# A change to a kernel

A Trainium2 kernel in raw Bass. Each change is traced through the code before it is run; then its result is given, and at the end why.

## The inputs

From the reference program:

~~~python
kernel_name = 'mk_seq_postln_d1_jaxref_r4_7e9052'
~~~

The reference program's inputs, by name, type and shape:

~~~text
L0_attn_x: float32 [8, 1024, 256]
L0_attn_Wq: float32 [256, 256]
L0_attn_bq: float32 [256]
L0_attn_Wk: float32 [256, 256]
L0_attn_bk: float32 [256]
L0_attn_Wv: float32 [256, 256]
L0_attn_bv: float32 [256]
L0_attn_Wo: float32 [256, 256]
L0_attn_bo: float32 [256]
L0_attn_gamma: float32 [256]
L0_attn_beta: float32 [256]
L0_ffn_w_gate: float32 [704, 256]
L0_ffn_w_up: float32 [704, 256]
L0_ffn_w_down: float32 [256, 704]
~~~

## The kernel

This version passes the check below. Parts that the changes do not touch are left out, as marked.

~~~python
from contextlib import ExitStack
import concourse.bass as bass
from concourse import mybir
F32 = mybir.dt.float32
F32R = mybir.dt.float32r
F16 = mybir.dt.float16
BF16 = mybir.dt.bfloat16
U16 = mybir.dt.uint16
ALU = mybir.AluOpType
ACT = mybir.ActivationFunctionType
AX = mybir.AxisListType
P = 128
BLK = 16
HD = 16
WIDE = 4 * HD
# ... lines 16 to 22 left out
def after(eng, sem, count):
    if count > 0:
        eng.wait_ge(sem, count)
def build(nc, x, Wq, bq, Wk, bk, Wv, bv, Wo, bo, gamma, beta, w_gate, w_up, w_down, out):
    B, S, D = x.shape
    I = w_gate.shape[0]
    KT = D // P
    TPB = S // P
    T = B * TPB
    NP = T // 2
    PPB = TPB // 2
    LAG = 4
    VW = D + I
    VB, VC = VW // BLK, 8
    XC = D // P
    HC = VC - XC
# ... lines 39 to 45 left out
    GC = P // BLK
    s_turned = nc.dram_tensor("scales_scratch", (GC, VC, P), F32, kind="Internal").ap()
    with ExitStack() as ctx:
        def sb(name, shape, dt=F32):
            return ctx.enter_context(nc.sbuf_tensor(name, shape, dt))
        def sem(name):
            return ctx.enter_context(nc.semaphore(name))
        resid = sb("resid", [P, T, D])
# ... lines 54 to 67 left out
        mhalf, mone, eps_k, upper = (sb(n, [P, 1]) for n in ("mhalf", "mone", "eps_k", "upper"))
# ... lines 69 to 105 left out
        vqc = [words(o, VC * P // 2) for o in (8947, 9587)]
# ... lines 107 to 112 left out
        end = T * D
# ... lines 114 to 121 left out
        wam, wsn, ws14, winv = (lnbuf[:, i * NB:(i + 1) * NB] for i in range(4))
        rows_st = lnbuf[0:2, 4 * NB:4 * NB + D + P]
        def halves(y):
            return y.bitcast(BF16).rearrange("p (n two) -> p n two", two=2)[:, :, 1]
        def blocks(a):
            return a.rearrange("p (g e) -> p g e", e=BLK)
        def each(a):
            return a.unsqueeze(2).broadcast_to([P, a.shape[1], BLK])
        def lines(a):
            return a.rearrange("p (r c) -> p r c", c=RW)
        xT_hi, xT_lo = (a[:, :].rearrange("p (k n) -> p k n", k=KT) for a in (actT_hi, actT_lo))
        vT_hi, vT_lo = (a[:, :].rearrange("p (s c n) -> p s c n", s=2, c=VC) for a in (actT_hi, actT_lo))
        def f32(a):
            return a.bitcast(F32)
        x_again, xs_again, rows_again = (resid[:, a:b, :] for a, b in ((4, 6), (6, 10), (10, 12)))
        xs_again = xs_again.rearrange("p (j k) d -> p j k d", j=2)
        BY_DMA = 12
        codes = wo_sb[:, :, :].rearrange("p k d -> p (k d)").bitcast(U16).rearrange("p (c n) -> p c n", c=VC)
        s_each = resid[:, 0:4, :].rearrange("p t d -> p (t d)").rearrange("p (c n) -> p c n", c=VC)
# ... lines 141 to 148 stand in the diff
        G_BANK, U_BANK, GU_BANK, T_BANK, AT_BANK, DN_BANK = 6, 7, 0, 4, 2, (3, 1)
        wk_in, wv_in, wq_in, wffn_in, rows_in, bv_in, bq_in, xb_in, late_in = (
            sem(n) for n in ("wk_in", "wv_in", "wq_in", "wffn_in", "rows_in", "bv_in", "bq_in", "xb_in", "late_in"))
        consts_set, small_set, cols_set, mask_s = sem("consts_set"), sem("small_set"), sem("cols_set"), sem("mask")
        watt_hi, watt_lo = sem("watt_hi"), sem("watt_lo")
        rows_zero, rows_st_s, rows_hi_s, rows_lo_s, rows_s = sem("rows_zero"), sem("rows_whole"), sem("rows_hi"), sem("rows_lo"), sem("rows_done")
        w_amax, w_nudged, w_scale_s, w_scaled, w_f16, w_half, w_rounded, w_deq = (
            sem(n) for n in ("w_amax", "w_nudged", "w_scales", "w_scaled", "w_f16", "w_half", "w_rounded", "w_deq"))
        wT_ps, wT_hi, wT_lo, wd_top, wd_low_copied = (
            sem(n) for n in ("wT_ps", "wT_hi", "wT_lo", "wd_top", "wd_low_copied"))
        x_in = [sem(f"x_in{i}") for i in range(PPB)]
        xT_ps, xT_hi_s, xT_lo_s = sem("xT_ps"), sem("xT_hi_done"), sem("xT_lo_done")
        kv_ps, k_exp, k_feat, v_s, k_sq, k_ssq, k_se, k_log, k_seed = (
            sem(n) for n in ("kv_ps", "k_exp", "k_feat", "v_done", "k_sq", "k_ssq", "k_se", "k_log", "k_seed"))
        nw_a, nw_b, nw_c, k_norm, k_hat = (sem(n) for n in ("newton_a", "newton_b", "newton_c", "k_norm", "k_hat"))
        kv_acc, kvt_s, mo_ps, mo_sb = sem("kv_acc"), sem("kvt_done"), sem("mo_ps"), sem("mo_sb")
        q_ps, q_r, q_e, q_feat = sem("q_ps"), sem("q_relu"), sem("q_exp"), sem("q_feat")
        xb_s = sem("x_plus_done")
        xs_out = [sem(f"xs_out{i}") for i in range(2)]
        xs_late_out, upper_zero, upper_set = sem("xs_late_out"), sem("upper_zero"), sem("upper_set")
        rows_again_in, x_again_in, xb_again, xs_again_out = (
            sem(n) for n in ("rows_again_in", "x_again_in", "xb_again", "xs_again_out"))
        xs_in = [sem(f"xs_in{i}") for i in range(2)]
        o_ps, y1_s, st_s, agg_s, ve_s, nm_s, pow_s, root_s, z1_s, zg_s, w1_s, x1_s, mv_set = (
            sem(n) for n in ("o_ps", "y1_done", "st_done", "aggregated", "ve_done", "nmean_done", "pow_done", "roots_done",
# ... lines 174 to 182 stand in the diff
        GU_TILES = 2 * I // P
        DW = KT * I
        NCH = NW // CW
        CH = [(c * CW, (c + 1) * CW) for c in range(NCH)]
        WG = []
        for n in range(KT):
            for k0, k1 in ((0, 4), (4, 6)):
                cols = [n * I + k * P for k in range(k0, k1)]
                WG.append((cols, wd_hi[:, k0:k1, n * P:(n + 1) * P], wd_lo[:, k0:k1, n * P:(n + 1) * P]))
        for i0, i1 in ((0, 4), (4, 8), (8, GU_TILES)):
            for k in range(KT):
                cols = [DW + i * D + k * P for i in range(i0, i1)]
                WG.append((cols, wgu_hi[:, k, i0 * P:i1 * P], wgu_lo[:, k, i0 * P:i1 * P]))
        CHUNK_STEP = [2, 4, 6, 8, 10, 12, 14, 16, 18, 19, 20]
        assert len(CHUNK_STEP) == NCH
        WG_STEP = {}
        for g, (cols, _, _) in enumerate(WG):
            ready = max([CHUNK_STEP[(max(cols) + P - 1) // CW] + 4] + [step + 1 for step in WG_STEP])
            WG_STEP[ready + (ready % PPB == 2)] = g
# ... lines 202 to 204 left out
        def wg_view(g):
            cols, hi, _ = WG[g]
            v = ps[:, wg_bank(g), 0:len(cols) * P]
            return v if len(hi.shape) == 2 else v.rearrange("p (k n) -> p k n", n=P)
        def wg_chunks(g):
            return (max(WG[g][0]) + P - 1) // CW + 1
        def chunk_at(step):
            return CHUNK_STEP.index(step) if step in CHUNK_STEP else None
        def there(t):
            return 0 <= t < T
        def pair(p):
            return 0 <= p < NP
        def joint(n):
            return there(n) or there(n - LAG)
        def by_dma(n):
            return joint(n) and n >= BY_DMA and (n - BY_DMA) % 2 == 0
        def earlier_by_dma(n):
            return max(0, (min(n, T + LAG) - BY_DMA + 1) // 2)
        def turned_on_pe(n):
            return n + 1 - earlier_by_dma(n + 1)
        def columns(n):
# ... lines 226 to 235 stand in the diff
            return p - 1 if p <= MERGE else p
        def mo_bank(b):
            return Q_BANK if b < B - 1 else KV_BANK + 1
        def at_bank(u):
            return T_BANK + u % 2 if u < 8 else (AT_BANK, T_BANK + 1)[u % 2] if u < 12 else AT_BANK
        def at_read(u):
            return u - 1 if u <= 12 else u
        def aggregated(t):
            return sum(min(max(c, 0), T) for c in (t + 9, t + 7, t - 4))
        def rooted(t):
            return t + 8
        FIRST, LAST = -9, T + 5
        SHIFT = 6
        MERGE = NP - 8
        TAIL = 12
        DEFER = NP - 4
        X_AGAIN = {17 + 6 * i: DEFER + i for i in range(NP - DEFER)}
        def x_biases_free(eng, p):
            eng.wait_ge(x_in[p % PPB], 16 * (p // PPB + 1))
# ... lines 255 to 260 left out
        def _(sp):
# ... lines 262 to 277 left out
            whole, part = I // P, I % P
            sp.dma_start(wraw[:, 0:DW].rearrange("p (n c) -> p n c", n=KT),
                         w_down.rearrange("(n p) c -> p n c", p=P)).then_inc(wffn_in, 16)
            sp.dma_start(gu[:, 0:whole, :], w_gate[0:whole * P, :].rearrange("(i p) d -> p i d", p=P)).then_inc(wffn_in, 16)
            sp.dma_start(gu[0:part, whole, :], w_gate[whole * P:I, :]).then_inc(wffn_in, 16)
            sp.dma_start(gu[part:P, whole, :], w_up[0:P - part, :]).then_inc(wffn_in, 16)
            sp.dma_start(gu[:, whole + 1:GU_TILES, :],
                         w_up[P - part:I, :].rearrange("(i p) d -> p i d", p=P)).then_inc(wffn_in, 16)
            def first(p):
                if p < DEFER:
                    sp.wait_ge(xb_s, 2 * p + 2)
                if p < MERGE:
                    sp.dma_start(x_plus[p], xs[:, p % 2, :, :, :].rearrange("p j k d -> p (j k d)")).then_inc(xs_out[p % 2], 16)
                elif p < DEFER:
                    sp.dma_start(x_plus[p], xs_late.rearrange("p j k d -> p (j k d)")).then_inc(xs_late_out, 16)
                if p + PPB < NP:
                    sp.wait_ge(xT_ps, p + 1)
                    load_x(p + PPB)
                if p in WG_STEP and WG_STEP[p] == 2 * KT - 1:
# ... lines 297 to 302 stand in the diff
                        sp.dma_start(rows_again[:, k, :], row.partition_broadcast(P)).then_inc(rows_again_in, 16)
                if t in X_AGAIN:
                    p = X_AGAIN[t]
                    b, r = p // PPB, p % PPB
                    after(sp, xb_again, 2 * (p - DEFER))
                    sp.dma_start(x_again.rearrange("p j d -> p (j d)"), x_rows[b * P:(b + 1) * P, 2 * r * D:(2 * r + 2) * D]).then_inc(x_again_in, 16)
                if t - 4 in X_AGAIN:
                    p = X_AGAIN[t - 4]
                    sp.wait_ge(xb_again, 2 * (p - DEFER) + 2)
                    sp.dma_start(x_plus[p], xs_again.rearrange("p j k d -> p (j k d)")).then_inc(xs_again_out, 16)
                if (t + 9) % 2 == 0 and pair((t + 9) // 2):
                    q = (t + 9) // 2
                    after(sp, w1_s, 2 * q - 2)
                    if q == MERGE:
                        sp.wait_ge(xs_late_out, 16 * (DEFER - MERGE))
                    if q == DEFER:
                        sp.wait_ge(xs_again_out, 16 * (NP - DEFER))
                    sp.dma_start(xs[:, q % 2, :, :, :].rearrange("p j k d -> p (j k d)"), x_plus[q]).then_inc(xs_in[q % 2], 16)
                if t % 2 == 0 and pair((t - 8) // 2):
                    r = (t - 8) // 2
# ... lines 323 to 330 stand in the diff
                sp.wait_ge(round_s, n + 1)
                sp.wait_ge(deq_s, n - 1)
                sp.dma_start_transpose(codes, vqc[n % 2].bitcast(U16)).then_inc(codes_in, 16)
            def repeat_scales(n):
                i = earlier_by_dma(n)
                sp.wait_ge(sT_s, i + 1)
                after(sp, s_each_in, 16 * i)
                whole = (VC - 1) * GC
                sp.dma_start(s_turned[:, 0:VC - 1, :].rearrange("g c t -> c g t"), sT[0:whole, :]).then_inc(sT_out, 16)
                half = GC // 2
                for k in range(2):
                    sp.dma_start(s_turned[k * half:(k + 1) * half, VC - 1, :],
                                 sT[whole:whole + half, :]).then_inc(sT_out, 16)
                sp.wait_ge(sT_out, 3 * 16 * (i + 1))
                if i == 0:
                    sp.wait_ge(r3_s, 4)
                sp.wait_ge(deq_s, n - 1)
                sp.dma_start(s_each.rearrange("p c n -> p (c n)"),
                             s_turned.rearrange("g c t -> g (c t)").unsqueeze(1).broadcast_to(
                                 [GC, BLK, VC * P])).then_inc(s_each_in, 16)
# ... lines 351 to 363 left out
        def _(pe):
            def split_product(dst, stat, mov, n, ended=True, shared=False):
                for k in range(n):
# ... lines 367 to 369 left out
                    last = nc.tensor.matmul(dst, sh, mh, start=False, stop=(ended and k == n - 1), skip_group_check=shared)
                return last
            def x_transpose(p):
# ... lines 373 to 375 left out
                for k in range(KT):
                    for jj in range(2):
                        last = nc.tensor.transpose(ps[:, X_BANK, (2 * k + jj) * P:(2 * k + jj + 1) * P],
                                                   xin[:, 2 * r + jj, k * P:(k + 1) * P], ident[:, :])
                last.then_inc(xT_ps, 1)
            def kv_project(p):
# ... lines 382 to 384 left out
                for jj in range(2):
                    bank = kv_banks(p) + jj
                    c = slice((p % PPB) * 2 * P + jj * P, (p % PPB) * 2 * P + (jj + 1) * P)
                    split_product(ps[:, bank, :], lambda k: (xT_hi[:, k, c], xT_lo[:, k, c]),
                                  lambda k: (wkv_hi[:, k, :], wkv_lo[:, k, :]), KT, ended=False, shared=True)
                    last = nc.tensor.matmul(ps[:, bank, 0:D], rows[:, D:], rows[:, 0:D], start=False, stop=True,
                                            skip_group_check=True)
                last.then_inc(kv_ps, 1)
            def kv_accumulate(p):
# ... lines 394 to 397 left out
                for jj in range(2):
                    for m in range(KT):
                        for g in range(P // WIDE):
                            c = m * P + g * WIDE
                            last = nc.tensor.matmul(ps[g * WIDE:(g + 1) * WIDE, KV_ACC, m * WIDE:(m + 1) * WIDE],
# ... lines 403 to 407 left out
                last.then_inc(kv_acc, 1)
            def q_project(u):
# ... lines 410 to 417 left out
                split_product(ps[:, Q_BANK + m, :],
                              lambda k: (wq_hi[:, k, m * P:(m + 1) * P], wq_lo[:, k, m * P:(m + 1) * P]),
                              lambda k: (xT_hi[:, k, c], xT_lo[:, k, c]), KT).then_inc(q_ps, 1)
            def kv_out(b):
# ... lines 422 to 429 left out
                for m in range(KT):
                    last = nc.tensor.matmul(ps[:, mo_bank(b), m * D:(m + 1) * D], kvt[:, m, :], wo_sb[:, m, :],
                                            start=True, stop=True)
                last.then_inc(mo_ps, 1)
            def weights_turn(g):
                pe.wait_ge(w_deq, wg_chunks(g))
                pe.wait_ge(q_feat, WG_PAIR[g] - 1)
                for i, c in enumerate(WG[g][0]):
                    last = nc.tensor.transpose(ps[:, wg_bank(g), i * P:(i + 1) * P], wraw[:, c:c + P], ident[:, :])
                last.then_inc(wT_ps, 1)
# ... lines 440 to 462 left out
            def attend(u):
# ... lines 464 to 472 left out
                for m in range(KT):
                    last = nc.tensor.matmul(ps[:, at_bank(u), 0:D], resid[:, u, m * P:(m + 1) * P], mo[:, u // TPB, m, :],
                                            start=(m == 0), stop=(m == KT - 1))
                last.then_inc(o_ps, 1)
            def gate_up(t, part):
                s = t % 2
                if part < 2:
                    if t == 0:
                        pe.wait_ge(q_feat, NP - 1 + part)
                    after(pe, h_s, 2 * t - 1)
                    c = slice(part * I, part * I + G0)
                    split_product(ps[:, (G_BANK, U_BANK)[part], :], lambda k: (vT_hi[:, s, k, :], vT_lo[:, s, k, :]),
                                  lambda k: (wgu_hi[:, k, c], wgu_lo[:, k, c]), KT).then_inc(gu_ps, 1)
                else:
                    after(pe, h_s, 2 * t)
                    tails = [w[:, :, :].rearrange("p k (w c) -> p k w c", w=2)[:, :, :, G0:I] for w in (wgu_hi, wgu_lo)]
                    split_product(ps[:, GU_BANK, 0:2 * G1].rearrange("p (w c) -> p w c", w=2),
                                  lambda k: (vT_hi[:, s, k, :], vT_lo[:, s, k, :]),
                                  lambda k: (tails[0][:, k, :, :], tails[1][:, k, :, :]), KT).then_inc(gu_ps, 1)
            def turn(n):
                c0, c1 = chunks(n)
                if n == 0:
                    pe.wait_ge(y1_s, 7)
# ... lines 496 to 502 stand in the diff
                last.then_inc(vT_ps, 1)
            def scales_turn(n):
                pe.wait_ge(scale_s, n + 1)
                pe.wait_ge(r3_s, n - 7)
# ... lines 507 to 512 stand in the diff
                if t == 0:
                    pe.wait_ge(wd_top, 1)
                    pe.wait_ge(mo_sb, B)
                dst = ps[:, DN_BANK[t % 2], 0:D]
                split_product(dst, lambda k: (vT_hi[:, s, XC + k, :], vT_lo[:, s, XC + k, :]),
                              lambda k: (wd_hi[:, k, :], wd_lo[:, k, :]), HC - 1, ended=False)
# ... lines 519 to 527 stand in the diff
                    turn(t + 1)
                if there(t):
                    gate_up(t, 2)
                if joint(t + 1) and t >= SHIFT and not by_dma(t + 1):
                    turn(t + 1)
                if by_dma(t + 3):
                    scales_turn(t + 3)
                if there(t + 9):
                    attend(t + 9)
                if there(t - LAG):
                    down(t - LAG)
            def warm_up(n):
                for i in range(n):
                    nc.tensor.transpose(ps[:, Q_BANK + 1, i % 4 * P:(i % 4 + 1) * P], ident[:, :], ident[:, :])
            pe.wait_ge(consts_set, 2)
            warm_up(10)
            for p in range(-1, MERGE + TAIL):
                first(p)
                if p >= MERGE:
                    step(FIRST + p - MERGE)
# ... lines 548 to 550 left out
        def _(act):
# ... lines 552 to 555 left out
            def x_high(p):
                act.wait_ge(xT_ps, p + 1)
                c = slice((p % PPB) * 2 * P, (p % PPB + 1) * 2 * P)
                nc.scalar.activation(xT_hi[:, :, c], ps[:, X_BANK, :].rearrange("p (k n) -> p k n", k=KT),
                                     ACT.Copy).then_inc(xT_hi_s, 1)
            def w_f16_chunk(c):
# ... lines 562 to 564 left out
                nc.scalar.activation(wqn[:, c % 2, :], halves(wy[:, c % 2, :]), ACT.Copy, scale=F16_ONE).then_inc(w_f16, 1)
                act.wait_ge(w_f16, c + 1)
                q = wqn[:, c % 2, :].bitcast(U16)
                nc.scalar.activation(q, q, ACT.Copy, bias=ROUND_HALF).then_inc(w_half, 1)
            def weights_high(g):
                act.wait_ge(wT_ps, g + 1)
                nc.scalar.activation(WG[g][1], wg_view(g), ACT.Copy).then_inc(wT_hi, 1)
            def k_seeds(p):
# ... lines 573 to 577 left out
                nc.scalar.activation(seed[:, p % 2, :], klog, ACT.Exp, scale=-0.5).then_inc(k_seed, 1)
            def q_maps(u):
# ... lines 580 to 582 left out
                nc.scalar.activation(qr, ps[:, Q_BANK + m, :], ACT.Relu, bias=bq_neg[:, m:m + 1], scale=-1.0).then_inc(q_r, 1)
                act.wait_ge(q_r, u + 1)
                after(act, q_feat, u)
                nc.scalar.activation(qe, qr, ACT.Exp, scale=-1.0).then_inc(q_e, 1)
            def k_exps(p):
# ... lines 588 to 590 left out
                nc.scalar.activation(kexp, ps[:, b:b + 2, 0:D], ACT.Exp, bias=mone[:, :]).then_inc(k_exp, 1)
# ... lines 592 to 595 left out
            def kv_out_copy(b):
                act.wait_ge(mo_ps, b + 1)
                nc.scalar.activation(mo[:, b, :, :], ps[:, mo_bank(b), :].rearrange("p (m d) -> p m d", m=KT),
                                     ACT.Copy).then_inc(mo_sb, 1)
            def first(p):
                if p == -1:
                    act.wait_ge(rows_st_s, 1)
                    nc.scalar.activation(rows_hi[:, :], rows_st, ACT.Copy).then_inc(rows_hi_s, 1)
                if pair(p + 1):
                    x_high(p + 1)
                if p == -1:
                    act.wait_ge(wk_in, 16)
                    nc.scalar.activation(wkv_hi[:, :, 0:D], wkv_st[:, :, 0:D], ACT.Copy).then_inc(watt_hi, 1)
                    act.wait_ge(wv_in, 16)
                    nc.scalar.activation(wkv_hi[:, :, D:2 * D], wkv_st[:, :, D:2 * D], ACT.Copy).then_inc(watt_hi, 1)
                    act.wait_ge(small_set, 4)
                if p == 0:
                    act.wait_ge(wq_in, 16)
                    nc.scalar.activation(wq_hi[:, :, :], wq_st, ACT.Copy).then_inc(watt_hi, 1)
# ... lines 615 to 630 left out
                    w_f16_chunk(chunk_at(p - 2))
                if p in WG_STEP:
                    weights_high(WG_STEP[p])
            def to_f16(n):
                a, b = columns(n)
                act.wait_ge(scaled, n + 1)
                after(act, round_s, n - 1)
                if by_dma(n):
                    nc.scalar.activation(vqb[n % 2][:, RN, 0:RW].bitcast(F16), halves(vy[:, n % 2, VW - RW:VW]), ACT.Copy,
                                         scale=F16_ONE)
                nc.scalar.activation(vqb[n % 2][:, a // RW:b // RW, 0:RW].bitcast(F16), lines(halves(vy[:, n % 2, a:b])),
                                     ACT.Copy, scale=F16_ONE).then_inc(f16_s, 1)
            def add_half(n):
                a, b = columns(n)
                act.wait_ge(f16_s, n + 1)
                q = vqb[n % 2][:, a // RW:b // RW + by_dma(n), 0:RW]
                nc.scalar.activation(q, q, ACT.Copy, bias=ROUND_HALF).then_inc(half_s, 1)
            def scales_copy(n):
                i = earlier_by_dma(n)
# ... lines 650 to 678 stand in the diff
                if t == 0:
                    act.wait_ge(kv_acc, NP)
                if part == 0:
                    nc.scalar.activation(gact[:, 0:G0], ps[:, G_BANK, :], ACT.Silu).then_inc(g_act, 1)
                else:
                    nc.scalar.activation(gact[:, G0:I], ps[:, GU_BANK, 0:G1], ACT.Silu).then_inc(g_act, 1)
            def ln1_apply(u, t):
                act.wait_ge(root_s, rooted(t))
                after(act, w1_s, u - 1)
                nc.scalar.activation(z1[:, u % 2, :], y1[:, u % 2, :], ACT.Identity, scale=rstd[:, t % 2, 0:1],
                                     bias=nmr[:, t % 2, 0:1]).then_inc(z1_s, 1)
            def ln2_apply(u, t):
                act.wait_ge(root_s, rooted(t))
                nc.scalar.activation(resid[:, u, :], w1[:, u % 3, :], ACT.Identity, scale=rstd[:, t % 2, 1:2],
                                     bias=nmr[:, t % 2, 1:2]).then_inc(x1_s, 1)
            def ln3_apply(u, t):
                act.wait_ge(root_s, rooted(t))
                if u == 0:
                    act.wait_ge(xs_late_out, 16 * (DEFER - MERGE))
                if u % 2 == 0:
                    after(act, stored[u // 2 % 2], u // 4 * 16)
# ... lines 700 to 705 stand in the diff
                    ln1_apply(t + 7, t)
                if there(t + 5):
# ... lines 708 to 721 stand in the diff
                    to_f16(t + 3)
                    add_half(t + 3)
            for p in range(-1, MERGE + TAIL):
                first(p)
                if p >= MERGE:
                    step(FIRST + p - MERGE)
                first_keys(p)
                if MERGE <= p < NP and joint(p - 30):
                    to_f16(p - 30)
                    add_half(p - 30)
            for t in range(FIRST + TAIL, LAST + 2):
                step(t)
        @block.vector
        def _(dve):
            nc.vector.memset(mhalf[:, :], -0.5).then_inc(small_set, 1)
            nc.vector.memset(mone[:, :], -1.0).then_inc(small_set, 1)
            nc.vector.memset(eps_k[:, :], EPS_K).then_inc(small_set, 1)
            nc.vector.memset(upper[:, :], 0.0).then_inc(upper_zero, 1)
            dve.wait_ge(upper_zero, 1)
            nc.vector.memset(upper[0:P // 2, :], 1.0).then_inc(upper_set, 1)
# ... lines 742 to 747 left out
            def x_low(p):
                dve.wait_ge(xT_hi_s, p + 1)
                c = slice((p % PPB) * 2 * P, (p % PPB + 1) * 2 * P)
                nc.vector.tensor_tensor(xT_lo[:, :, c], ps[:, X_BANK, :].rearrange("p (k n) -> p k n", k=KT),
                                        f32(xT_hi[:, :, c]), ALU.subtract).then_inc(xT_lo_s, 1)
# ... lines 753 to 768 left out
            def weights_low(g):
                dve.wait_ge(wT_hi, g + 1)
                nc.vector.tensor_tensor(WG[g][2], wg_view(g), f32(WG[g][1]), ALU.subtract).then_inc(wT_lo, 1)
# ... lines 772 to 774 left out
            def q_features(u):
                g, m = u // KT, u % KT
                dve.wait_ge(q_e, u + 1)
                nc.vector.scalar_tensor_tensor(out=resid[:, 4 * g:4 * g + 4, m * P:(m + 1) * P],
                                               in0=ps[:, Q_BANK + m, :].rearrange("p (j n) -> p j n", n=P),
# ... lines 780 to 782 left out
            def k_features(p):
# ... lines 784 to 786 left out
                nc.vector.scalar_tensor_tensor(out=kf[:, p % 2, :].rearrange("p (j c) -> p j c", j=2), in0=kexp, scalar=1.0,
                                               in1=ps[:, b:b + 2, 0:D], op0=ALU.min, op1=ALU.max).then_inc(k_feat, 1)
            def v_bias(p):
                after(dve, kv_acc, p - 2)
                b = kv_banks(p)
                nc.vector.tensor_tensor(vb[:, p % 3, :, :], ps[:, b:b + 2, D:2 * D],
# ... lines 793 to 808 left out
            def mask_heads(b):
# ... lines 810 to 812 left out
                for m in range(KT):
                    last = nc.vector.tensor_tensor(kvt[:, m, :].rearrange("p (g e) -> p g e", g=groups),
                                                   ps[:, KV_ACC, m * WIDE:(m + 1) * WIDE].unsqueeze(1).broadcast_to(
                                                       [P, groups, WIDE]),
                                                   headmask[:, :].rearrange("p (g e) -> p g e", g=groups), ALU.mult)
                last.then_inc(kvt_s, 1)
            def first(p):
                if p == -1:
                    dve.wait_ge(rows_hi_s, 1)
                    dve.wait_ge(rows_zero, 1)
                    nc.vector.tensor_tensor(rows[0:2, 0:D], rows_st[:, 0:D], f32(rows_hi[:, 0:D]),
                                            ALU.subtract).then_inc(rows_lo_s, 1)
# ... lines 825 to 829 left out
                if p == -1:
                    for i, c in enumerate((slice(0, D), slice(D, 2 * D))):
                        dve.wait_ge(watt_hi, i + 1)
                        nc.vector.tensor_tensor(wkv_lo[:, :, c], wkv_st[:, :, c], f32(wkv_hi[:, :, c]),
                                                ALU.subtract).then_inc(watt_lo, 1)
                if p == 0:
                    dve.wait_ge(watt_hi, 3)
                    nc.vector.tensor_tensor(wq_lo[:, :, :], wq_st, f32(wq_hi[:, :, :]), ALU.subtract).then_inc(watt_lo, 1)
# ... lines 838 to 861 left out
            def amax_x(n):
                dve.wait_ge(x1_s, n + 1)
                after(dve, scale_s, n - 1)
                nc.vector.tensor_reduce(am[:, n % 2, 0:XR, 0:4], resid[:, n, :].rearrange("p (r c e) -> p r c e", c=4, e=BLK),
                                        AX.X, ALU.max, apply_absolute_value=True).then_inc(am_s, 1 if there(n - LAG) else 2)
            def amax_h(n):
                dve.wait_ge(h_s, 2 * (n - LAG) + 2)
                after(dve, scale_s, n - 1)
                nc.vector.tensor_reduce(am[:, n % 2, XR:RN, 0:4],
                                        h[:, n % 2, :].rearrange("p (r c e) -> p r c e", c=4, e=BLK),
                                        AX.X, ALU.max, apply_absolute_value=True).then_inc(am_s, 1 if there(n) else 2)
            def joint_scales(n):
                s = n % 2
                a, b = columns(n)
                r = slice(a // RW, b // RW)
                g = slice(a // BLK, b // BLK)
                dve.wait_ge(am_s, 2 * n + 2)
                after(dve, scaled, n - 1)
                after(dve, deq_s, n - 3)
                four = [v.rearrange("p (r c) -> p r c", c=4) for v in (sn[:, s, g], s14[:, n % 4, g])]
                nc.vector.tensor_scalar(four[0], am[:, s, r, 0:4], NUDGE / 6.0, SCALE_MIN * NUDGE, ALU.mult,
                                        ALU.max).then_inc(sn_s, 1)
                nc.vector.tensor_scalar(four[1], am[:, s, r, 0:4], 1.0 / 6.0 / F16_ONE, SCALE_MIN / F16_ONE, ALU.mult, ALU.max)
                dve.wait_ge(sn_s, n + 1)
                nc.vector.reciprocal(inv[:, s, g], sn[:, s, g]).then_inc(scale_s, 1)
            def cut(n):
                a, b = columns(n)
                dve.wait_ge(half_s, n + 1)
                after(dve, deq_s, n - 1)
                if by_dma(n):
# ... lines 892 to 909 stand in the diff
                    dve.wait_ge(gu_ps, 3 * t + 2)
                    if there(t - 2):
                        dve.wait_ge(scaled, t + 3)
                    nc.vector.tensor_tensor(h[:, t % 2, 0:G0], gact[:, 0:G0], ps[:, U_BANK, :], ALU.mult).then_inc(h_s, 1)
                else:
                    nc.vector.tensor_tensor(h[:, t % 2, G0:I], gact[:, G0:I], ps[:, GU_BANK, G1:2 * G1],
                                            ALU.mult).then_inc(h_s, 1)
            def residual(u):
                dve.wait_ge(dn_ps, u + 1)
                after(dve, ob_s, u - 1)
                nc.vector.tensor_tensor(r3[:, u % 2, :], ps[:, DN_BANK[u % 2], 0:D], resid[:, u, :], ALU.add).then_inc(r3_s, 1)
            def ln1_sum(u):
                dve.wait_ge(o_ps, u + 1)
                dve.wait_ge(xs_in[u // 2 % 2], 16 * (u // 4 + 1))
                after(dve, z1_s, u - 1)
                nc.vector.tensor_tensor(y1[:, u % 2, :], ps[:, at_bank(u), 0:D], xs[:, u // 2 % 2, u % 2, 0, :],
                                        ALU.add).then_inc(y1_s, 1)
            def aggregate(i, t, count):
                dve.wait_ge(st_s, count)
                nc.vector.bn_aggr(mv[:, (t + 1) % 2, i, :], st[:, i, :]).then_inc(agg_s, 1)
            def step(t):
                n1, n2, n3 = there(t + 8), there(t + 6), there(t - 5)
                have = aggregated(t - 1)
                if n3:
                    residual(t - 5)
                if joint(t + 2):
                    cut(t + 2)
                if there(t + 4):
                    amax_x(t + 4)
                if n1:
                    ln1_sum(t + 8)
                if n3:
                    dve.wait_ge(r3_s, t - 4)
                    nc.vector.bn_stats(st[:, 2, :], r3[:, (t - 5) % 2, :]).then_inc(st_s, 1)
# ... lines 944 to 949 stand in the diff
                    dve.wait_ge(w1_s, t + 7)
                    nc.vector.bn_stats(st[:, 1, :], w1[:, (t + 6) % 3, :]).then_inc(st_s, 1)
                if n1 or n2 or n3:
                    after(dve, root_s, rooted(t - 1))
                if n3:
                    aggregate(2, t, have + 1)
                if n1:
# ... lines 957 to 971 stand in the diff
                    if t - 2 - kind in X_AGAIN:
                        x_biases_again(X_AGAIN[t - 2 - kind], kind)
            dve.wait_ge(rows_in, 16)
            dve.wait_ge(small_set, 4)
            nc.vector.tensor_scalar(rows_st[:, 0:D], rows_st[:, 0:D], 1.0, None, ALU.add).then_inc(rows_st_s, 1)
            for p in range(-1, MERGE + TAIL):
                first(p)
                if p >= MERGE:
                    step(FIRST + p - MERGE)
                first_keys(p)
                if MERGE <= p < NP and joint(p - 29):
                    joint_scales(p - 29)
            for t in range(FIRST + TAIL, LAST + 1):
                step(t)
        @block.gpsimd
        def _(pool):
            nc.gpsimd.memset(ident[:, :], 0.0).then_inc(consts_set, 1)
            pool.wait_ge(consts_set, 1)
            nc.gpsimd.affine_select(out=ident[:, :], in_=ident[:, :], compare_op=ALU.not_equal, fill=1.0, base=0,
# ... lines 991 to 1030 left out
            def x_biases(p):
# ... lines 1032 to 1034 left out
                for kind, row in enumerate((bo_b, beta_b)):
# ... lines 1036 to 1050 left out
            def roots(t):
# ... lines 1052 to 1055 left out
                after(pool, z1_s, min(t + 6, T))
                after(pool, x1_s, min(t + 4, T))
# ... lines 1058 to 1066 left out
            def over_scales(n):
                s = n % 2
                pool.wait_ge(scale_s, n + 1)
                after(pool, f16_s, n - 1)
                if n < 2:
                    pool.wait_ge(xT_ps, NP - 3 + 2 * n)
                if there(n - LAG):
                    last = nc.gpsimd.tensor_tensor(blocks(vy[:, s, D:VW]), blocks(h[:, s, :]), each(inv[:, s, D // BLK:VB]),
                                                   ALU.mult)
                if there(n):
                    last = nc.gpsimd.tensor_tensor(blocks(vy[:, s, 0:D]), blocks(resid[:, n, :]), each(inv[:, s, 0:D // BLK]),
                                                   ALU.mult)
                last.then_inc(scaled, 1)
            def ln1_affine(u):
                pool.wait_ge(z1_s, u + 1)
                nc.gpsimd.tensor_tensor(z1[:, u % 2, :], z1[:, u % 2, :], gamma_b[:, :], ALU.mult).then_inc(zg_s, 1)
                pool.wait_ge(zg_s, u + 1)
                pool.wait_ge(xs_in[u // 2 % 2], 16 * (u // 4 + 1))
                after(pool, x1_s, u - 2)
                nc.gpsimd.tensor_tensor(w1[:, u % 3, :], z1[:, u % 2, :], xs[:, u // 2 % 2, u % 2, 1, :],
                                        ALU.add).then_inc(w1_s, 1)
            def dequantise_turned(n):
# ... lines 1089 to 1095 stand in the diff
                a, b = columns(n)
                pool.wait_ge(round_s, n + 1)
                after(pool, vT_ps, turned_on_pe(n - 2))
                if there(n - LAG):
                    t0 = VW - P // 2
                    nc.gpsimd.tensor_tensor(blocks(va[:, (n + 1) % 2, VW:VC * P]), blocks(vqc[n % 2].bitcast(F16)[:, t0:VW]),
                                            each(s14[:, n % 4, t0 // BLK:VB]), ALU.mult)
                nc.gpsimd.tensor_tensor(blocks(va[:, (n + 1) % 2, a:b]), blocks(vqc[n % 2].bitcast(F16)[:, a:b]),
                                        each(s14[:, n % 4, a // BLK:b // BLK]), ALU.mult).then_inc(deq_s, 1)
            def step(t):
                if t == FIRST + 2:
                    pool.wait_ge(late_in, 2 * 16)
                if by_dma(t + 1):
                    dequantise_turned(t + 1)
                elif joint(t + 1) and t > SHIFT:
                    dequantise(t + 1)
                if joint(t + 3):
                    over_scales(t + 3)
                if there(t + 7):
                    ln1_affine(t + 7)
                if joint(t + 2) and t < SHIFT:
# ... lines 1117 to 1145 left out
~~~

## The check

Each version is built for the chip and then run in the instruction-level simulator with its race detector on. The run must end, and the outputs must be finite and agree with the reference within bounds. A version can fail by a data race, a semaphore race, a deadlock, NaN or inf, wrong values, a read of memory that it has not written, or a refusal by the build. The simulator fills memory that was never written with NaN and refuses most reads of bytes that still belong to an earlier tile.

## Change 1, to the kernel above

~~~diff
--- before.py
+++ after.py
@@ -141,8 +141,7 @@
         def v_turned(n):
             return va[:, (n + 1) % 2, :].rearrange("p (c n) -> p c n", c=VC)
         ps = ctx.enter_context(nc.psum_tensor("banks", [P, 8, 512], F32))
-        def v_in_banks(a):
-            return ps[:, 4:6, :].rearrange("p b (c n) -> p (b c) n", n=P)[:, a:VC, :]
+        v_ps = ps[:, 4:6, :].rearrange("p b (c n) -> p (b c) n", n=P)
         def scales_bank(n):
             return DN_BANK[n % 2]
         X_BANK, KV_ACC, KV_BANK, Q_BANK = 0, 1, 2, 6
@@ -174,9 +173,9 @@
                              "z1_done", "zg_done", "w1_done", "x1_done", "mv_set"))
         am_s, sn_s, scale_s, scaled, f16_s, half_s, round_s, deq_s = (
             sem(n) for n in ("amax", "nudged", "scales", "scaled", "f16", "half", "rounded", "dequantised"))
-        vT_ps, vT_hi_s, vT_lo_s = sem("vT_ps"), sem("vT_hi"), sem("vT_lo")
+        vT_ps, x_hi_s, x_lo_s, h_hi_s, h_lo_s = (sem(n) for n in ("vT_ps", "x_hi", "x_lo", "h_hi", "h_lo"))
         sT_ps, sT_s, sT_out, codes_in = (sem(n) for n in ("scales_turned", "scales_copied", "scales_out", "codes_in"))
-        v_ps, s_each_in = sem("v_in_banks"), sem("scales_in")
+        x_ps, h_ps, s_each_in = sem("x_in_banks"), sem("h_in_banks"), sem("scales_in")
         gu_ps, g_act, h_s = sem("gu_ps"), sem("g_act"), sem("h_done")
         dn_ps, r3_s, ob_s = sem("dn_ps"), sem("r3_done"), sem("ob_done")
         stored = [sem(f"stored{i}") for i in range(2)]
@@ -226,10 +225,8 @@
             return 0 if there(n) else D, VW if there(n - LAG) else D
         def chunks(n):
             return 0 if there(n) else XC, VC if there(n - LAG) else XC
-        def bank_chunks(n):
-            c0, c1 = chunks(n)
-            return [(ps[:, T_BANK + a // 4, a % 4 * P:(a % 4 + b - a) * P].rearrange("p (k n) -> p k n", n=P), a, b)
-                    for a, b in ((c0, min(c1, 4)), (4, c1)) if a < b]
+        def h_parts(n):
+            return max(0, min(n, T + LAG - 1) - LAG + 1)
         def kv_banks(p):
             return KV_BANK + 2 * (p % 2) if p < MERGE else KV_BANK
         def kv_read(p):
@@ -297,6 +294,8 @@
                     sp.wait_ge(wT_lo, 2 * KT)
                     sp.dma_start(f32(wd_lo[P // 2:P, HC - 1, :]), f32(wd_lo[0:P // 2, HC - 1, :])).then_inc(wd_low_copied, 16)
             def step(t):
+                if by_dma(t + 2):
+                    turn_codes(t + 2)
                 if t == min(X_AGAIN):
                     sp.wait_ge(r3_s, 12)
                     for k, row in enumerate((bo, beta)):
@@ -323,8 +322,6 @@
                     sp.wait_ge(ob_s, 2 * r + 2)
                     sp.dma_start(out_rows[r // PPB * P:(r // PPB + 1) * P, r % PPB * 2 * D:(r % PPB + 1) * 2 * D],
                                  ob[:, r % 2, :, :].rearrange("p j d -> p (j d)")).then_inc(stored[r % 2], 16)
-                if by_dma(t + 2):
-                    turn_codes(t + 2)
                 if by_dma(t + 3):
                     repeat_scales(t + 3)
             def turn_codes(n):
@@ -496,7 +493,8 @@
                 if n == LAG:
                     pe.wait_ge(y1_s, 12)
                 pe.wait_ge(deq_s, n + 1)
-                after(pe, vT_lo_s, n)
+                after(pe, x_lo_s, min(n, T))
+                after(pe, h_lo_s, h_parts(n - 1))
                 for c in range(c0, c1):
                     last = nc.tensor.transpose(ps[:, T_BANK + c // 4, (c % 4) * P:(c % 4 + 1) * P],
                                                va[:, (n + 1) % 2, c * P:(c + 1) * P], ident[:, :])
@@ -507,6 +505,7 @@
                 nc.tensor.transpose(ps[0:VB, scales_bank(n), 0:P], s14[:, n % 4, :], ident[:, :]).then_inc(sT_ps, 1)
             def down(t):
                 s = (t + LAG) % 2
+                pe.wait_ge(h_lo_s, h_parts(t + LAG))
                 after(pe, r3_s, t - 1)
                 if by_dma(t + LAG + 2):
                     pe.wait_ge(sT_s, earlier_by_dma(t + LAG + 2) + 1)
@@ -519,9 +518,8 @@
                 nc.tensor.matmul(dst, vT_lo[:, s, VC - 1, :], wd_lo[:, HC - 1, :], start=False, stop=False)
                 nc.tensor.matmul(dst, vT_hi[:, s, VC - 1, :], wd_hi[:, HC - 1, :], start=False, stop=True).then_inc(dn_ps, 1)
             def step(t):
-                if joint(t):
-                    pe.wait_ge(vT_lo_s, t + 1)
                 if there(t):
+                    pe.wait_ge(x_lo_s, t + 1)
                     gate_up(t, 0)
                     gate_up(t, 1)
                 if joint(t + 1) and t < SHIFT:
@@ -650,29 +648,35 @@
                 act.wait_ge(sT_ps, i + 1)
                 after(act, sT_out, 3 * 16 * i)
                 nc.scalar.activation(sT[:, :], ps[0:VB, scales_bank(n), 0:P], ACT.Copy).then_inc(sT_s, 1)
-            def high_turned(n):
-                act.wait_ge(deq_s, n + 1)
-                if there(n - 2):
+            def high_x(n):
+                if by_dma(n):
+                    act.wait_ge(deq_s, n + 1)
                     act.wait_ge(gu_ps, 3 * n - 3)
-                act.wait_ge(dn_ps, n - 1 - LAG)
-                a, v = chunks(n)[0], v_turned(n)
-                nc.scalar.activation(vT_hi[:, n % 2, a:VC - 1, :], v[:, a:VC - 1, :], ACT.Copy).then_inc(vT_hi_s, 1)
-                nc.scalar.activation(vT_hi[:, n % 2, VC - 1, :], v[:, VC - 1, :], ACT.Copy,
-                                     scale=upper[:, :]).then_inc(vT_hi_s, 1)
-                act.wait_ge(vT_lo_s, n)
-                nc.scalar.activation(v_in_banks(a), v[:, a:VC, :], ACT.Copy).then_inc(v_ps, 1)
-            def high(n):
-                act.wait_ge(vT_ps, turned_on_pe(n))
-                parts = bank_chunks(n)
-                for view, a, b in parts:
-                    whole = min(b, VC - 1)
-                    last = nc.scalar.activation(vT_hi[:, n % 2, a:whole, :], view[:, 0:whole - a, :], ACT.Copy)
-                    if n == LAG:
-                        act.wait_ge(upper_set, 1)
-                    if b == VC:
-                        last = nc.scalar.activation(vT_hi[:, n % 2, whole, :], view[:, whole - a, :], ACT.Copy,
-                                                    scale=upper[:, :])
-                    last.then_inc(vT_hi_s, 3 - len(parts))
+                else:
+                    act.wait_ge(vT_ps, turned_on_pe(n))
+                source = v_turned(n) if by_dma(n) else v_ps
+                nc.scalar.activation(vT_hi[:, n % 2, 0:XC, :], source[:, 0:XC, :], ACT.Copy).then_inc(x_hi_s, 1)
+                if by_dma(n):
+                    act.wait_ge(x_lo_s, n)
+                    act.wait_ge(h_lo_s, h_parts(n - 1))
+                    nc.scalar.activation(v_ps[:, 0:XC, :], source[:, 0:XC, :], ACT.Copy).then_inc(x_ps, 1)
+            def high_h(n):
+                act.wait_ge(x_lo_s, min(n + 1, T))
+                if by_dma(n):
+                    act.wait_ge(deq_s, n + 1)
+                    act.wait_ge(dn_ps, n - 1 - LAG)
+                else:
+                    act.wait_ge(vT_ps, turned_on_pe(n))
+                source = v_turned(n) if by_dma(n) else v_ps
+                nc.scalar.activation(vT_hi[:, n % 2, XC:VC - 1, :], source[:, XC:VC - 1, :], ACT.Copy)
+                if n == LAG:
+                    act.wait_ge(upper_set, 1)
+                nc.scalar.activation(vT_hi[:, n % 2, VC - 1, :], source[:, VC - 1, :], ACT.Copy,
+                                     scale=upper[:, :]).then_inc(h_hi_s, 1)
+                if by_dma(n):
+                    act.wait_ge(x_lo_s, min(n, T))
+                    act.wait_ge(h_lo_s, h_parts(n - 1))
+                    nc.scalar.activation(v_ps[:, XC:VC, :], source[:, XC:VC, :], ACT.Copy).then_inc(h_ps, 1)
             def silu(t, part):
                 act.wait_ge(gu_ps, 3 * t + (1, 3)[part])
                 after(act, h_s, 2 * t + part - 1)
@@ -700,6 +704,8 @@
                 nc.scalar.activation(ob[:, u // 2 % 2, u % 2, :], r3[:, u % 2, :], ACT.Identity, scale=rstd[:, t % 2, 2:3],
                                      bias=nmr[:, t % 2, 2:3]).then_inc(ob_s, 1)
             def step(t):
+                if there(t - LAG):
+                    high_h(t)
                 if there(t):
                     silu(t, 0)
                 if there(t + 7):
@@ -708,14 +714,12 @@
                     ln2_apply(t + 5, t)
                 if there(t - 6):
                     ln3_apply(t - 6, t)
-                if joint(t + 1) and t < SHIFT:
-                    high(t + 1)
+                if there(t + 1) and t < SHIFT:
+                    high_x(t + 1)
                 if there(t):
                     silu(t, 1)
-                if by_dma(t + 1):
-                    high_turned(t + 1)
-                elif joint(t + 1) and t >= SHIFT:
-                    high(t + 1)
+                if there(t + 1) and t >= SHIFT:
+                    high_x(t + 1)
                 if by_dma(t + 3):
                     scales_copy(t + 3)
                 if joint(t + 3) and not pair(t + 33):
@@ -892,18 +896,18 @@
                     b = VC * P
                 nc.vector.tensor_scalar(lines(vqc[n % 2].bitcast(U16)[:, a:b]), vqb[n % 2][:, a // RW:b // RW, 0:RW],
                                         ROUND_MASK, None, ALU.bitwise_and).then_inc(round_s, 1)
-            def low(n):
-                parts = bank_chunks(n)
-                for i, (view, a, b) in enumerate(parts):
-                    dve.wait_ge(vT_hi_s, 2 * n + 1 + i)
-                    last = nc.vector.tensor_tensor(vT_lo[:, n % 2, a:b, :], view, f32(vT_hi[:, n % 2, a:b, :]), ALU.subtract)
-                last.then_inc(vT_lo_s, 1)
-            def low_turned(n):
-                a = chunks(n)[0]
-                dve.wait_ge(vT_hi_s, 2 * n + 2)
-                dve.wait_ge(v_ps, earlier_by_dma(n) + 1)
-                nc.vector.tensor_tensor(vT_lo[:, n % 2, a:VC, :], v_in_banks(a), f32(vT_hi[:, n % 2, a:VC, :]),
-                                        ALU.subtract).then_inc(vT_lo_s, 1)
+            def low_x(n):
+                dve.wait_ge(x_hi_s, n + 1)
+                if by_dma(n):
+                    dve.wait_ge(x_ps, earlier_by_dma(n) + 1)
+                nc.vector.tensor_tensor(vT_lo[:, n % 2, 0:XC, :], v_ps[:, 0:XC, :], f32(vT_hi[:, n % 2, 0:XC, :]),
+                                        ALU.subtract).then_inc(x_lo_s, 1)
+            def low_h(n):
+                dve.wait_ge(h_hi_s, h_parts(n))
+                if by_dma(n):
+                    dve.wait_ge(h_ps, earlier_by_dma(n) + 1)
+                nc.vector.tensor_tensor(vT_lo[:, n % 2, XC:VC, :], v_ps[:, XC:VC, :], f32(vT_hi[:, n % 2, XC:VC, :]),
+                                        ALU.subtract).then_inc(h_lo_s, 1)
             def gated(t, part):
                 dve.wait_ge(g_act, 2 * t + part + 1)
                 if part == 0:
@@ -944,6 +948,8 @@
                 if n1:
                     dve.wait_ge(y1_s, t + 9)
                     nc.vector.bn_stats(st[:, 0, :], y1[:, (t + 8) % 2, :]).then_inc(st_s, 1)
+                if there(t - LAG):
+                    low_h(t)
                 if there(t):
                     gated(t, 0)
                 if n2:
@@ -957,15 +963,13 @@
                     aggregate(0, t, have + n3 + 1)
                 if n2:
                     aggregate(1, t, have + n3 + n1 + 1)
-                if joint(t + 1) and t < SHIFT:
-                    low(t + 1)
+                if there(t + 1) and t < SHIFT:
+                    low_x(t + 1)
                 if there(t):
                     gated(t, 1)
                     amax_h(t + 4)
-                if by_dma(t + 1):
-                    low_turned(t + 1)
-                elif joint(t + 1) and t >= SHIFT:
-                    low(t + 1)
+                if there(t + 1) and t >= SHIFT:
+                    low_x(t + 1)
                 if joint(t + 4) and not pair(t + 33):
                     joint_scales(t + 4)
                 for kind in range(2):
@@ -1089,7 +1093,8 @@
                 i, a = earlier_by_dma(n), chunks(n)[0]
                 pool.wait_ge(codes_in, 16 * (i + 1))
                 pool.wait_ge(s_each_in, 16 * (i + 1))
-                pool.wait_ge(vT_lo_s, n - 1)
+                pool.wait_ge(x_lo_s, min(n - 1, T))
+                pool.wait_ge(h_lo_s, h_parts(n - 2))
                 nc.gpsimd.tensor_tensor(v_turned(n)[:, a:VC, :], codes[:, a:VC, :].bitcast(F16), s_each[:, a:VC, :],
                                         ALU.mult).then_inc(deq_s, 1)
             def dequantise(n):
~~~

### Trace

1. Hunks in order.
- `v_in_banks(a)` becomes a fixed view `v_ps` of banks 4 and 5.
- `vT_hi_s`, `vT_lo_s` and semaphore `v_ps` become `x_hi_s`, `x_lo_s`, `h_hi_s`, `h_lo_s`, `x_ps`, `h_ps`.
- `bank_chunks` goes and `h_parts` comes.
- SP `turn_codes(t + 2)` moves to the top of its step.
- PE `turn` and `down` get split waits, and the `joint(t)` wait on `vT_lo_s` becomes `x_lo_s` inside `there(t)`.
- ACT `high`/`high_turned` become `high_x` and `high_h`, with `high_h(t)` first in step t.
- DVE `low`/`low_turned` become `low_x` and `low_h`, with `low_h(t)` before `gated(t, 0)`.
- Pool `dequantise_turned` gets two waits.

2. Sizes. `ps[:, bank, 0:D]` beside `D:2*D` in a 512-column bank gives D=256, so KT=XC=2. VC=8 gives HC=6. The pairing of `joint(p - 30)` with `t + 3` gives MERGE=24, so NP=32 and T=64. Chunks 0-3 lie in bank 4 and 4-7 in bank 5, so the x part (0,1) shares bank 4 with h chunks 2,3.

3. Are the counts right? `h_parts(n)=max(0,min(n,67)-3)`: n=3 gives 0, n=4 gives 1, n=67 gives 64. `high_h(n)` runs for n=4..67, 64 times, one increment each, and `low_h` waits `h_hi_s` at `h_parts(n)`. `high_x` runs for n=0..63 (steps -1..62), and `low_x(n)` waits n+1. `h_ps` rises at n=12,14,..,66. At n=64 `earlier_by_dma(64)+1`=27, and 12..64 holds 27 evens. `x_ps` at n=62 waits 26, and 12..62 holds 26. All agree, and each semaphore has one incrementing engine working in program order, so no wait can be met by a foreign increment.

4. Does PE overwrite banks 4 and 5 too early? `turn(n)` waits `x_lo_s >= min(n, T)` and `h_lo_s >= h_parts(n-1)`, which is `low_x(n-1)` and `low_h(n-1)` finished. Each of those followed the ACT reads or writes of the same item. For n=13, item 12 came through ACT: its `v_ps` writes precede `x_ps`/`h_ps`, waited for by `low_x(12)` and `low_h(12)`. The bank is free.

5. Do ACT and DVE collide in bank 4? The Trainium skill says any two engines in one bank and quadrant at once raise the collision, reads included. `high_h(n)` reads chunks 2..7 while `low_x(n)` might read chunks 0,1; `act.wait_ge(x_lo_s, min(n + 1, T))` stands before it. `high_x(n)` on the PE path might meet `low_h(n-1)`, but it waits `vT_ps` for `turn(n)`, which itself waited `h_parts(n-1)`. On the DMA path the `v_ps` write waits both `x_lo_s >= n` and `h_lo_s >= h_parts(n-1)`. The h copy follows the same first wait of `high_h`, and its write needs `low_h(n-1)`, also waited. No pair is left unordered.

6. Is vT_hi/vT_lo slot n%2 free? Its x readers are `gate_up(n-2)`, its h readers `down(n-2-LAG)`, because `gate_up` uses k<2 and `down` uses XC+k. On the DMA path `high_x` waits `gu_ps >= 3n-3`, the third part of item n-2; `high_h` waits `dn_ps >= n-5`, which includes `down(n-6)`. On the PE path `turn(n)` is issued in step n-1, after both in step n-2, and the skill says matmuls complete in program order. `low_x` and `low_h` write behind the ACT increments, so they inherit this.

7. Do the readers get finished data? `gate_up(t)` is behind `x_lo_s >= t+1`; `down(t-4)` is behind `h_lo_s >= h_parts(t)`. For step 67, `down(63)` waits 64, which `low_h(67)` supplies. `down` for t=64..67 no longer needs an x wait, and reads no x chunk.

8. Can va be overwritten early? `dequantise_turned(n)` writes va[1]. Its last reader was item n-2: PE `turn(10)` for n=12, ACT otherwise. It waits `x_lo_s >= min(n-1,T)` and `h_parts(n-2)`, so both `low` calls for n-2 ended, each behind the last ACT copy. n=66: 64 and h_parts(64)=61, fine. Odd items use va[0], with the unchanged `vT_ps` wait; `turned_on_pe(13)`=13 is turn 13's own count. ACT never reads va[0].

9. Is there a cycle? Middle step t=20. PE needs `x_lo_s` 21 from DVE step 19. ACT `high_h(20)` needs x_lo 21, deq 21, dn_ps 15 (PE step 18) and h_lo for 19 (DVE step 19). DVE step 20 reaches `low_h(20)` after `residual(15)` (PE step 19), `cut(22)` and `ln1_sum(28)` (PE step 19 `attend`). Then PE `turn(21)` waits `low_h(20)`, placed before `gated(20,0)`, and deq_s 22, whose Pool part needs `cut(21)` of DVE step 19. `high_x(21)` follows silu(20,1), which needs only `gate_up(20,2)`; that waits h_s 40, from DVE step 19. `low_x(21)` comes last. Everything points backwards or forwards in one direction.

10. Early steps, t=4, below SHIFT. `turn(5)` sits between `gate_up(4,1)` and `gate_up(4,2)` and waits `low_h(4)`. That needs `high_h(4)`, first on ACT, waiting vT_ps 5 (`turn(4)`, PE step 3). `high_x(5)` precedes silu(4,1), and `low_x(5)` precedes `gated(4,1)`. No circle. `upper_set` is awaited at n=4 before the first scaled copy. The first use of bank 5 in `turn(4)` keeps `y1_s >= 12`, from `ln1_sum(11)` in DVE step 3, ahead of any wait on item 4.

11. Does the SP move block? `by_dma(t+2)` needs even t. The xs loads and the X_AGAIN branches (17+6i, plus 4) fall on odd t, so only the out store is now behind `turn_codes`. That waits `round_s >= t+3`: `cut(t+2)` needs `half_s` t+3 from ACT step t-1. The newest `stored` wait there is for stores SP issued by step t-2 or earlier. No cycle. `deq_s >= n-1` still covers `codes`, since item n-2 has been consumed; `vqc` is unchanged.

12. Legality. `v_ps[:, 2:8, :]` spans adjacent banks, and ACT and DVE each take one PSUM operand, fp32 writes. The h operands in SBUF start at partition 0. The tail with n=64..67 writes only chunks 2..7 and `down` reads only those. No printed line uses a retired name after the change; omitted lines cannot be checked.

13. Correction to step 5: the x copy into `v_ps` and PE must be compared too. PE's preceding writer is `turn(n-1)`, complete before `low_x(n-1)`, which is awaited; for n=12 that is `turn(11)` and x_lo 12. Closed.

14. Weighing. No fault was found. The riskiest new access is the ACT read of h chunks in bank 4 while DVE works on the x chunks of that bank; `act.wait_ge(x_lo_s, min(n + 1, T))` closes it. Omitted lines leave slight doubt. The forecast is a pass.

Verdict before the run: it passes the check (chance of passing: 89 in 100).

### Result

The version passed the check.

## Why change 1 passed

A near version failed with a data race:

~~~text
PsumBankConflict: PSUM bank conflict (core 0): Activation READ(banks) and the earlier DVE READ(banks) both use PSUM bank 4, partitions 0-31, and nothing orders them: the earlier instruction is DVE instruction #367 and engine Activation is only synchronized with DVE instructions through #361.
Prior Instruction I-8993 : DVE TensorTensor wait:S[x_hi]>=5 out=[dt.float32r@actT_lo_set:[[2048, 128], [1, 256]]] in=[dt.float32@banks_set+2048:[[4096, 128], [1, 256]], dt.float32@actT_hi_set:[[2048, 128], [1, 256]]] op=AluOpType.subtract  update:S[x_lo]++1
[cut]
~~~

From that version to this one:

~~~diff
--- before.py
+++ after.py
@@ -662,4 +662,5 @@
                     nc.scalar.activation(v_ps[:, 0:XC, :], source[:, 0:XC, :], ACT.Copy).then_inc(x_ps, 1)
             def high_h(n):
+                act.wait_ge(x_lo_s, min(n + 1, T))
                 if by_dma(n):
                     act.wait_ge(deq_s, n + 1)
~~~

The delicate place is PSUM bank 4. At the joint items x chunks 0 and 1 share it with h chunks 2 and 3, and the change splits their handling: DVE `low_x(n)` reads the first pair while ACT `high_h(n)` reads the second. `turn(n)` fills all the chunks before one `vT_ps` increment, so `vT_ps` alone does not separate the two readers.

The added line `act.wait_ge(x_lo_s, min(n + 1, T))` does: ACT starts only after the `x_lo_s` increment of `low_x(n)`. For n=4 it waits for 5. For n from 64 to 67 no x part exists and 64 is the last count.

The near version lacked that line. Its message names I-8993, a DVE subtract with `wait:S[x_hi]>=5` that reads 256 columns of bank 4 and raises `x_lo`: `low_x(4)`, DVE instruction #367. ACT was ordered only through #361. The message cuts off the ACT instruction; likely it is the first copy of `high_h(4)`, which there waited only for `vT_ps`.

The deciding rule is that two engines in one bank and quadrant collide even when both only read. It stands in the message and in the Trainium skill's PSUM page, and the page adds that disjoint columns do not help. The page gives error 1004 and wrong reads on trn2. Neither version has a chip run (not run).

The trace in hindsight. The forecast was right. Step 5 decided it, naming the bank 4 pair and its wait; step 14 ranked it as the riskiest access. Recounted: `h_parts(67)` is 64, `earlier_by_dma(64)+1` is 27, `turned_on_pe(13)` is 13, and at t=20 the waits are `x_lo_s` 21, `dn_ps` 15 and `h_s` 40. Step 2 inferred D, NP and T from printed slices and loop guards. Step 12 left retired names in omitted lines open; the successful build and run settle that for this version, as they do the deadlock questions of steps 9 to 11 in the simulator.

To carry over. When a conversion of one PSUM tile is split into parts handled by two engines, check every bank that both parts share, reads against reads included, and find the semaphore that makes the second part's reader wait for the first part's reader, not just for the writer.
